# A change to a kernel

A Trainium2 kernel in Tile for eight cores. Each change is traced through the code before it is run; then its result is given, and at the end why.

## The inputs

From the reference program:

~~~python
kernel_name = 'mk_adj_preln_d1_adj_r2_890202'
_drawn_inputs = setup_float32
def setup_float32(seed: int=0):
    np.random.seed(seed)
    _w = jnp.asarray
    def _rec_inputs():
        import jax
        import jax.numpy as jnp
        _gk = jax.random.key(0)
        x = -0.0005207 + 1.001 * jax.random.normal(jax.random.fold_in(_gk, 1), (8192, 128), jnp.float32)
        _a = jax.random.bernoulli(jax.random.fold_in(_gk, 2), 0.000976562, (8192, 8192))
        _a = jnp.logical_or(_a, jnp.swapaxes(_a, -1, -2))
        _a = jnp.logical_or(_a, jnp.eye(8192, dtype=bool))
        _af = _a.astype(jnp.float32)
        _af = _af * jax.random.uniform(jax.random.fold_in(_gk, 3), (8192, 8192), jnp.float32, 0.05, 1)
        adj = _af
        return (x, adj)
    x, adj = _rec_inputs()
    def _L0_gnn_setup():
        import jax, jax.numpy as jnp
        import numpy as np
        N = 8192
        IN_DIM = 128
        OUT_DIM = 128
        def _message(X, A, W):
            deg = jnp.sum(A, axis=1, keepdims=True)
            A_norm = A / jnp.where(deg > 0, deg, 1.0)
            return A_norm @ X @ W
        key = jax.random.key(0)
        k1, k2, k3, k4 = jax.random.split(key, 4)
        X = jax.random.normal(k1, (N, IN_DIM), dtype=jnp.float32)
        A = jax.random.uniform(k2, (N, N), dtype=jnp.float32)
        W_in = jax.random.normal(k3, (IN_DIM, OUT_DIM), dtype=jnp.float32) / np.sqrt(IN_DIM)
        W_out = jax.random.normal(k4, (IN_DIM, OUT_DIM), dtype=jnp.float32) / np.sqrt(IN_DIM)
        return {'X': X, 'A': A, 'W_in': W_in, 'W_out': W_out}
    _L0_gnn_all = _L0_gnn_setup()
    _L0_gnn_in = {k: v for k, v in _L0_gnn_all.items() if k in ('W_in', 'W_out')}
    del _L0_gnn_all
    return {'x': x, 'adj': adj, 'L0_gnn_W_in': _L0_gnn_in['W_in'], 'L0_gnn_W_out': _L0_gnn_in['W_out']}
def setup_float32(seed=0):
    import zlib
    import numpy as np
    out = dict(_drawn_inputs(seed))
    spreads = {}
    factors = {}
    for name, (base, spread) in spreads.items():
        noise = np.random.default_rng([zlib.crc32(name.encode()), seed]).standard_normal(out[name].shape)
        drawn = base * np.exp(spread * noise) if base else spread * noise
        out[name] = jnp.asarray(drawn.astype(out[name].dtype))
    for name, factor in factors.items():
        out[name] = (out[name] * factor).astype(out[name].dtype)
    return out
def setup_inputs():
    return {k: jnp.asarray(v).astype(jnp.bfloat16) for k, v in setup_float32(0).items()}
~~~

## The kernel

This version passes the check below.

~~~python
import concourse.bass as bass
import concourse.tile as tile
from concourse import mybir
from concourse.masks import make_identity
from contextlib import ExitStack
FP32 = mybir.dt.float32
BF16 = mybir.dt.bfloat16
U32 = mybir.dt.uint32
ALU = mybir.AluOpType
ACTF = mybir.ActivationFunctionType
GROUPS = [list(range(8))]
EPS = 1e-5
W = 130
RING = 6
def input_shard_spec():
    return {}
def kernel(tc, ins, outs):
    nc = tc.nc
    x, adj = ins["x"], ins["adj"]
    w_in, w_out = ins["L0_gnn_W_in"], ins["L0_gnn_W_out"]
    out = outs[0]
    with ExitStack() as es:
        const = es.enter_context(tc.tile_pool(name="const", bufs=1))
        lpool = es.enter_context(tc.tile_pool(name="lpool", bufs=RING))
        tpool = es.enter_context(tc.tile_pool(name="tpool", bufs=2))
        spool = es.enter_context(tc.tile_pool(name="spool", bufs=2))
        zpool = es.enter_context(tc.tile_pool(name="zpool", bufs=2))
        ps = es.enter_context(
            tc.tile_pool(name="ps", bufs=1, space=bass.MemoryType.PSUM)
        )
        pid = nc.sync.partition_id()
        pid_act = nc.scalar.partition_id()
        xs = const.tile([128, 4, 256], BF16, name="xs")
        xv = x[:, :].rearrange("(g k c q s) d -> c k g q (s d)", g=4, k=4, c=8, s=2)
        def load_x(eng, core, k):
            eng.dma_start(
                out=xs[:, k, :],
                in_=xv[bass.ds(core, 1), k, :, :, :].rearrange("o g q e -> (o g) q e"),
            )
        wi = const.tile([128, 128], BF16, name="wi")
        wo = const.tile([128, 128], BF16, name="wo")
        epst = const.tile([128, 1], FP32, name="epst")
        nc.gpsimd.memset(epst[:], EPS)
        warm = const.tile([128, 1], FP32, name="warm")
        load_x(nc.sync, pid, 0)
        load_x(nc.scalar, pid_act, 1)
        nc.scalar.activation(warm[:], epst[:], ACTF.Sqrt)
        av = adj[:, :].rearrange(
            "(a t c r s) (g k j) -> c t k g r s a j", a=4, t=4, c=8, s=2, g=4, k=4
        )
        lt = {}
        def load(kp, t2, behind=None):
            t = lpool.tile([128, 2, 4, 512], BF16, name="lt")
            lt[kp, t2] = t
            for g in range(4):
                last = nc.sync.dma_start(
                    out=t[32 * g : 32 * g + 32, :, :, :],
                    in_=av[bass.ds(pid, 1), t2, kp, g, :, :, :, :].rearrange(
                        "o r s a j -> (o r) s a j"
                    ),
                )
                if behind is not None:
                    follow(last, behind, "the first exchange goes ahead of the loads")
                    behind = None
        gran = [(kp, t2) for kp in range(4) for t2 in range(4)]
        load(*gran[0])
        load_x(nc.sync, pid, 2)
        load_x(nc.sync, pid, 3)
        idle = const.tile([128, 512], BF16, name="idle")
        nc.vector.memset(idle[:], 0.0)
        pw = ps.tile([128, 512], FP32, name="m")
        for _ in range(10):
            nc.tensor.matmul(
                pw[:], lhsT=idle[:, 0:128], rhs=idle[:], start=True, stop=True
            )
        ident = const.tile([128, 128], BF16, name="ident")
        make_identity(nc, ident[:])
        sel = const.tile([128, 4, 4, 32], BF16, name="sel")
        for g in range(4):
            nc.gpsimd.tensor_copy(
                sel[:, :, g, :], ident[:].rearrange("p (a r) -> p a r", a=4)
            )
        nc.gpsimd.dma_start(out=wi[:], in_=w_in[:, :])
        nc.gpsimd.dma_start(out=wo[:], in_=w_out[:, :])
        gall = const.tile([128, 4, 8, 2 * W], BF16, name="gall")
        zrecv = [const.tile([128, 8, 256], BF16, name=f"zrecv{k}") for k in range(4)]
        oall = const.tile([128, 4, 8, 256], BF16, name="oall")
        cs = [const.tile([128, 8, 2, 1 + (k == 3)], FP32, name=f"cs{k}") for k in range(4)]
        crecv = [
            const.tile([128, 8, 2, 1 + (k == 3)], FP32, name=f"crecv{k}") for k in range(4)
        ]
        cc = es.enter_context(
            tc.collective(
                replica_groups=GROUPS,
                shared_outs=[gall[:], *[z[:] for z in zrecv], oall[:], *[c[:] for c in crecv]],
                sems=16,
            )
        )
        st = const.tile([128, 8, 6], FP32, name="st")
        mv = const.tile([128, 8, 2], FP32, name="mv")
        rstd = const.tile([128, 8], FP32, name="rstd")
        hh = spool.tile([128, 2, 8, 128], BF16, name="scr")
        hn, hT = hh[:, 0, :, :], hh[:, 1, :, :]
        h4 = const.tile([128, 4, 8, 128], BF16, name="h4")
        gmine = const.tile([128, 4, 2, W], BF16, name="gmine")
        nc.gpsimd.memset(gmine[:, :, :, 128:130], 1.0)
        def stats(kp):
            for t in (2 * kp, 2 * kp + 1):
                d0 = 128 * (t % 2)
                nc.vector.bn_stats(st[:, t, :], xs[:, kp, d0 : d0 + 128])
            for t in (2 * kp, 2 * kp + 1):
                nc.vector.bn_aggr(mv[:, t, :], st[:, t, :])
        def root(t0, t1):
            nc.scalar.activation(
                rstd[:, t0:t1], mv[:, t0:t1, 1], ACTF.Sqrt, bias=epst[:]
            )
        def recip(t0, t1):
            nc.vector.reciprocal(rstd[:, t0:t1], rstd[:, t0:t1])
        def scale(kp, eng):
            for t in (2 * kp, 2 * kp + 1):
                d0 = 128 * (t % 2)
                eng.tensor_scalar(
                    hn[:, t, :],
                    xs[:, kp, d0 : d0 + 128],
                    mv[:, t, 0:1],
                    rstd[:, t : t + 1],
                    op0=ALU.subtract,
                    op1=ALU.mult,
                )
        pts, phs, pgs = {}, {}, {}
        def turn(kp):
            pts[kp] = ps.tile([128, 2, 128], BF16, name="y1")
            for s in range(2):
                nc.tensor.transpose(pts[kp][:, s, :], hn[:, 2 * kp + s, :], ident[:])
        def spread(kp, a2, bank):
            ph = ps.tile([128, 2, 256], FP32, name=bank)
            phs[kp, a2] = ph
            for aa in range(2):
                nc.tensor.matmul(
                    ph[:, aa, :],
                    lhsT=sel[:, 2 * a2 + aa, :, :].rearrange("p g r -> p (g r)"),
                    rhs=hn[:, 2 * kp : 2 * kp + 2, :].rearrange("p t d -> p (t d)"),
                    start=True,
                    stop=True,
                )
        def keep_columns(kp):
            nc.scalar.activation(hT[:, 2 * kp : 2 * kp + 2, :], pts[kp][:], ACTF.Relu)
        def keep_rows(kp, a2, on_dve=False):
            dst = h4[:, 2 * a2 : 2 * a2 + 2, 2 * kp : 2 * kp + 2, :].rearrange(
                "p a t d -> p a (t d)"
            )
            if on_dve:
                nc.vector.tensor_scalar(dst, phs[kp, a2][:], 0.0, None, op0=ALU.max)
            else:
                nc.scalar.activation(dst, phs[kp, a2][:], ACTF.Relu)
        def project(kp):
            pgs[kp] = ps.tile([128, 2, 128], FP32, name="y1")
            for s in range(2):
                nc.tensor.matmul(
                    pgs[kp][:, s, :],
                    lhsT=hT[:, 2 * kp + s, :],
                    rhs=wi[:],
                    start=True,
                    stop=True,
                )
            return nc.scalar.copy(gmine[:, kp, :, 0:128], pgs[kp][:])
        def follow(later, earlier, reason):
            tc.add_manual_dep(
                later.ins,
                earlier.ins.name,
                mybir.DependencyInfo(
                    mybir.DependencyClass.Sync, mybir.DependencyReason.DATA
                ),
                reason=reason,
            )
        def send_g(kp, behind=None):
            inc = cc.remote_dma_broadcast_einops(
                gall[:, kp, :, :],
                gmine[:, kp, :, :].rearrange("p s w -> p (s w)"),
                remote_sem=cc.sems[kp],
                repeat="R p f -> S p R f",
            )
            if behind is not None:
                follow(cc.last_trigger, behind, "the first loads go ahead of the exchange")
            cc.wait_inc(cc.sems[kp], inc, acquire=[gall[:, kp, :, :]])
        zb = {}
        tt = {}
        zs = {}
        yb = [None] * 3
        junk_a = const.tile([128, 1024], BF16, name="junk_a")
        junk_v = [const.tile([128, 512], BF16, name=f"junk_v{i}") for i in range(2)]
        xo = const.tile([128, 8, 128], FP32, name="xo")
        omine = const.tile([128, 4, 256], BF16, name="omine")
        slot_of = {0: (2, 0), 1: (2, 1), 2: (0, 0), 3: (0, 1), 4: (1, 0), 5: (1, 1), 6: (0, 2), 7: (1, 2)}
        def y_of(i):
            bank, slot = slot_of[i]
            return yb[bank][:, slot, :]
        def do_z(kp, t2, ss=(0, 1)):
            if t2 == 0 and ss[0] == 0:
                zb[kp] = [ps.tile([128, 512], FP32, name=f"z{g}") for g in range(4)]
                zs[kp] = zpool.tile([128, 8, 256], BF16, name="zs")
            for s in ss:
                for a in range(4):
                    for g in range(4):
                        nc.tensor.matmul(
                            zb[kp][g][:],
                            lhsT=h4[32 * g : 32 * g + 32, a, 2 * t2 + s, :],
                            rhs=lt[kp, t2][32 * g : 32 * g + 32, s, a, :],
                            start=(t2 == 0 and s == 0 and a == 0),
                            stop=(t2 == 3 and s == 1 and a == 3),
                            tile_position=(32 * g, 0),
                        )
        def evac_z(kp):
            for g in range(4):
                dst = zs[kp][:, :, 64 * g : 64 * g + 64]
                src = zb[kp][g][:].rearrange("p (c j) -> p c j", c=8)
                if kp < 3 or g % 2:
                    nc.scalar.copy(dst, src)
                else:
                    nc.vector.tensor_copy(dst, src)
        def do_t(kp, t2):
            if t2 == 0:
                tt[kp] = tpool.tile([128, 8, 1024, 2], BF16, name="tt")
            src = (
                lt[kp, t2][:]
                .rearrange("p s a j -> p (s a j)")
                .bitcast(U32)
                .rearrange("p (a b c) -> p b a c", a=8, b=8)
            )
            dst = (
                tt[kp][:]
                .rearrange("p b i s -> p (b i s)")
                .bitcast(U32)
                .rearrange("p (b t a r) -> p t b a r", b=8, t=4, a=8)
            )
            for b in range(0, 8, 4):
                done = nc.vector.transpose(dst[:, t2, b : b + 4, :, :], src[:, b : b + 4, :, :])
            return done
        halved = {}
        def rows_of(kp, h):
            return (0, 1024) if kp < 3 else (512 * h, 512 * h + 512)
        def halve(kp, bs, h=0):
            i0, i1 = rows_of(kp, h)
            half = (i1 - i0) // 2
            for b in bs:
                f = spool.tile([128, 512, 2], FP32, name="scr")
                nc.gpsimd.tensor_tensor(
                    f[:, 0:half, :],
                    tt[kp][:, b, i0 : i0 + half, :],
                    tt[kp][:, b, i0 + half : i1, :],
                    op=ALU.add,
                )
                halved[kp, b, h] = f[:, 0:half, :]
        def sum_on_act(kp, bs, h=0):
            i0, i1 = rows_of(kp, h)
            for b in bs:
                src = halved.get((kp, b, h), tt[kp][:, b, i0:i1, :])
                for s in range(2):
                    nc.scalar.activation(
                        junk_a[:, 0 : src.shape[1]],
                        src[:, :, s],
                        ACTF.Copy,
                        accum_out=cs[kp][:, b, s, h : h + 1],
                    )
        def sum_on_dve(kp, bs, h=0):
            i0, i1 = rows_of(kp, h)
            half = (i1 - i0) // 2
            for b in bs:
                for s in range(2):
                    nc.vector.scalar_tensor_tensor(
                        junk_v[s][:, 0:half],
                        tt[kp][:, b, i0 : i0 + half, s],
                        1.0,
                        tt[kp][:, b, i0 + half : i1, s],
                        op0=ALU.mult,
                        op1=ALU.add,
                        accum_out=cs[kp][:, b, s, h : h + 1],
                    )
        def send_z(kp):
            inc = cc.remote_dma_broadcast_einops(
                zrecv[kp][:],
                zs[kp][:],
                remote_sem=cc.sems[4 + kp],
                rearrange="R p S f -> S p R f",
            )
            cc.wait_inc(cc.sems[4 + kp], inc, acquire=[zrecv[kp][:]])
        def send_c(kp):
            inc = cc.remote_dma_broadcast_einops(
                crecv[kp][:].rearrange("p c s h -> p c (s h)"),
                cs[kp][:].rearrange("p c s h -> p c (s h)"),
                remote_sem=cc.sems[12 + kp],
                rearrange="R p S f -> S p R f",
            )
            cc.wait_inc(cc.sems[12 + kp], inc, acquire=[crecv[kp][:]])
        def do_y(kp, t2, tiles=(0, 1)):
            if yb[0] is None:
                for i in range(3):
                    yb[i] = ps.tile([128, 3, 129], FP32, name=f"y{i}")
            for i in [2 * t2 + n for n in tiles]:
                for b in range(8):
                    for s in range(2):
                        nc.tensor.matmul(
                            y_of(i),
                            lhsT=tt[kp][:, b, 128 * i : 128 * i + 128, s],
                            rhs=gall[:, kp, b, s * W : s * W + 129],
                            start=(kp == 0 and b == 0 and s == 0 and slot_of[i][1] == 0),
                            stop=(kp == 3 and b == 7 and s == 1),
                            skip_group_check=True,
                        )
        def guarded_reciprocal(dst, src, low):
            nc.vector.tensor_scalar(low, src, 0.0, None, op0=ALU.is_le)
            nc.vector.scalar_tensor_tensor(
                dst, src, 0.0, low, op0=ALU.max, op1=ALU.add
            )
            nc.vector.reciprocal(dst, dst)
        rc = const.tile([128, 8], FP32, name="rc")
        rr = const.tile([128, 8], FP32, name="rr")
        low = const.tile([128, 8], FP32, name="low")
        cdeg = const.tile([128, 8], FP32, name="cdeg")
        def do_rc(kp):
            two = slice(2 * kp, 2 * kp + 2)
            cr, axis = crecv[kp][:].rearrange("p c s h -> p s c h"), mybir.AxisListType.XY
            nc.vector.tensor_reduce(cdeg[:, two], cr, axis=axis, op=ALU.add)
            guarded_reciprocal(rc[:, two], cdeg[:, two], low[:, two])
        zsum = const.tile([128, 3, 256], BF16, name="zsum")
        f2 = const.tile([128, 2, 256], FP32, name="f2")
        def reduce_z(kp):
            zr = zrecv[kp]
            f4 = spool.tile([128, 4, 256], FP32, name="scr")
            nc.gpsimd.tensor_tensor(
                f4[:], zr[:, 0:4, :], zr[:, 4:8, :], op=ALU.add
            )
            nc.gpsimd.tensor_tensor(f2[:], f4[:, 0:2, :], f4[:, 2:4, :], op=ALU.add)
            nc.gpsimd.tensor_tensor(
                zsum[:, kp, :], f2[:, 0, :], f2[:, 1, :], op=ALU.add
            )
        def do_xo(kp):
            pz = ps.tile([128, 2, 128], FP32, name="m")
            parts = [zrecv[kp][:, c, :] for c in range(8)]
            if kp < 3:
                parts = [zsum[:, kp, :]]
            for s in range(2):
                for c, part in enumerate(parts):
                    nc.tensor.matmul(
                        pz[:, s, :],
                        lhsT=part.rearrange("p (m s) -> p s m", s=2)[:, s, :],
                        rhs=wo[:],
                        start=(c == 0),
                        stop=(c == len(parts) - 1),
                    )
            for s in range(2):
                nc.vector.scalar_tensor_tensor(
                    xo[:, 2 * kp + s, :],
                    pz[:, s, :],
                    rc[:, 2 * kp + s : 2 * kp + s + 1],
                    xs[:, kp, 128 * s : 128 * s + 128],
                    op0=ALU.mult,
                    op1=ALU.add,
                )
        ov = out[:, :].rearrange("(g k c q s) d -> k g q c (s d)", g=4, k=4, c=8, s=2)
        def finish(kp):
            two = slice(2 * kp, 2 * kp + 2)
            if kp == 3:
                for i in (6, 7):
                    guarded_reciprocal(
                        rr[:, i : i + 1], y_of(i)[:, 128:129], low[:, i : i + 1]
                    )
            else:
                bank, slot = slot_of[2 * kp]
                guarded_reciprocal(
                    rr[:, two], yb[bank][:, slot : slot + 2, 128], low[:, two]
                )
            for s in range(2):
                i = 2 * kp + s
                nc.vector.scalar_tensor_tensor(
                    omine[:, kp, 128 * s : 128 * s + 128],
                    y_of(i)[:, 0:128],
                    rr[:, i : i + 1],
                    xo[:, i, :],
                    op0=ALU.mult,
                    op1=ALU.add,
                )
            inc = cc.remote_dma_broadcast_einops(
                oall[:, kp, :, :],
                omine[:, kp, :],
                remote_sem=cc.sems[8 + kp],
                repeat="R p f -> S p R f",
            )
            cc.wait_inc(cc.sems[8 + kp], inc, acquire=[oall[:, kp, :, :]])
            for g in range(4):
                (nc.scalar if kp == 3 and g % 2 else nc.sync).dma_start(
                    out=ov[kp, g, :, :, :], in_=oall[32 * g : 32 * g + 32, kp, :, :]
                )
        es.enter_context(
            tc.manual_schedule(
                engines={
                    mybir.EngineType.PE,
                    mybir.EngineType.DVE,
                    mybir.EngineType.Activation,
                    mybir.EngineType.Pool,
                }
            )
        )
        def step_sums(kp):
            halve(kp, (4, 5))
            sum_on_act(kp, (2,))
            evac_z(kp)
            send_z(kp)
            halve(kp, (6, 7))
            sum_on_dve(kp, (0, 1))
            sum_on_act(kp, (4, 3, 5, 6, 7))
            reduce_z(kp)
            send_c(kp)
        stats(0)
        root(0, 2)
        stats(1)
        root(2, 4)
        recip(0, 2)
        scale(0, nc.vector)
        recip(2, 4)
        scale(1, nc.vector)
        turn(0)
        keep_columns(0)
        spread(0, 0, "y0")
        spread(0, 1, "m")
        first = project(0)
        keep_rows(0, 0)
        keep_rows(0, 1, True)
        send_g(0)
        load(*gran[1], behind=first)
        for n in range(2, 16):
            load(*gran[n])
        turn(1)
        spread(1, 0, "y0")
        spread(1, 1, "m")
        keep_columns(1)
        keep_rows(1, 0)
        keep_rows(1, 1)
        do_t(0, 0)
        do_z(0, 0, (0,))
        project(1)
        do_z(0, 0, (1,))
        stats(2)
        stats(3)
        root(4, 8)
        recip(4, 8)
        scale(2, nc.vector)
        scale(3, nc.vector)
        do_y(0, 0)
        turn(2)
        spread(2, 0, "y0")
        spread(2, 1, "m")
        keep_columns(2)
        keep_rows(2, 0)
        keep_rows(2, 1)
        do_t(0, 1)
        do_z(0, 1)
        project(2)
        spread(3, 0, "m")
        keep_rows(3, 0)
        do_y(0, 1, (0,))
        turn(3)
        spread(3, 1, "m")
        keep_columns(3)
        keep_rows(3, 1)
        do_y(0, 1, (1,))
        project(3)
        send_g(1, do_t(0, 2))
        do_z(0, 2)
        do_t(0, 3)
        do_z(0, 3)
        do_y(0, 2)
        do_y(0, 3)
        step_sums(0)
        send_g(2, do_t(1, 0))
        do_t(1, 1)
        do_z(1, 0)
        do_z(1, 1)
        do_y(1, 0)
        do_y(1, 1)
        do_t(1, 2)
        send_g(3, do_t(1, 3))
        do_z(1, 2)
        do_z(1, 3)
        step_sums(1)
        do_y(1, 2)
        do_y(1, 3)
        do_t(2, 0)
        do_t(2, 1)
        do_z(2, 0)
        do_z(2, 1)
        do_z(2, 2)
        do_t(2, 2)
        do_t(2, 3)
        do_z(2, 3)
        step_sums(2)
        do_y(2, 0)
        do_y(2, 1)
        do_t(3, 0)
        do_t(3, 1)
        do_rc(0)
        do_xo(0)
        do_z(3, 0)
        do_z(3, 1)
        do_t(3, 2)
        sum_on_dve(3, (0, 1, 2, 3))
        sum_on_act(3, (4, 5, 6, 7))
        do_z(3, 2)
        do_rc(1)
        do_xo(1)
        do_t(3, 3)
        do_z(3, 3)
        evac_z(3)
        send_z(3)
        do_y(3, 0)
        sum_on_dve(3, (0, 1, 2, 3), 1)
        sum_on_act(3, (4, 5, 6, 7), 1)
        send_c(3)
        do_rc(2)
        do_xo(2)
        finish(0)
        do_y(3, 1)
        finish(1)
        do_y(2, 2)
        do_y(3, 2)
        finish(2)
        do_y(2, 3)
        do_rc(3)
        do_xo(3)
        do_y(3, 3)
        finish(3)
~~~

## The check

Each version is built for the chip and then run in the instruction-level simulator with its race detector on. The run must end, and the outputs must be finite and agree with the reference within bounds. A version can fail by a data race, a semaphore race, a deadlock, NaN or inf, wrong values, a read of memory that it has not written, or a refusal by the build. The simulator fills memory that was never written with NaN and refuses most reads of bytes that still belong to an earlier tile. Tile gives a tile its slot at its first write; tiles of one tag take their slots in the order in which the code first writes them, while other ready work may be reordered; a deadlock over slots is found when the kernel is built.

## Change 1, to the kernel above

~~~diff
--- before.py
+++ after.py
@@ -23,7 +23,7 @@
         const = es.enter_context(tc.tile_pool(name="const", bufs=1))
         lpool = es.enter_context(tc.tile_pool(name="lpool", bufs=RING))
         tpool = es.enter_context(tc.tile_pool(name="tpool", bufs=2))
-        spool = es.enter_context(tc.tile_pool(name="spool", bufs=2))
+        spool = es.enter_context(tc.tile_pool(name="spool", bufs=3))
         zpool = es.enter_context(tc.tile_pool(name="zpool", bufs=2))
         ps = es.enter_context(
             tc.tile_pool(name="ps", bufs=1, space=bass.MemoryType.PSUM)
@@ -358,7 +358,7 @@
                     op1=ALU.add,
                 )
         ov = out[:, :].rearrange("(g k c q s) d -> k g q c (s d)", g=4, k=4, c=8, s=2)
-        def finish(kp):
+        def finish_sum(kp):
             two = slice(2 * kp, 2 * kp + 2)
             if kp == 3:
                 for i in (6, 7):
@@ -370,6 +370,7 @@
                 guarded_reciprocal(
                     rr[:, two], yb[bank][:, slot : slot + 2, 128], low[:, two]
                 )
+        def finish(kp):
             for s in range(2):
                 i = 2 * kp + s
                 nc.vector.scalar_tensor_tensor(
@@ -402,14 +403,17 @@
             )
         )
         def step_sums(kp):
-            halve(kp, (4, 5))
-            sum_on_act(kp, (2,))
+            halve(kp, (5, 6))
+            sum_on_act(kp, (3,))
             evac_z(kp)
             send_z(kp)
-            halve(kp, (6, 7))
-            sum_on_dve(kp, (0, 1))
-            sum_on_act(kp, (4, 3, 5, 6, 7))
-            reduce_z(kp)
+            if kp == 2:
+                reduce_z(1)
+            halve(kp, (7,))
+            sum_on_dve(kp, (0, 1, 2))
+            sum_on_act(kp, (5, 4, 6, 7))
+            if kp != 1:
+                reduce_z(kp)
             send_c(kp)
         stats(0)
         root(0, 2)
@@ -498,13 +502,14 @@
         do_y(2, 1)
         do_t(3, 0)
         do_t(3, 1)
+        do_z(3, 0)
+        do_z(3, 1)
+        do_y(2, 2)
+        do_t(3, 2)
         do_rc(0)
         do_xo(0)
-        do_z(3, 0)
-        do_z(3, 1)
-        do_t(3, 2)
-        sum_on_dve(3, (0, 1, 2, 3))
-        sum_on_act(3, (4, 5, 6, 7))
+        sum_on_dve(3, (0, 1, 2))
+        sum_on_act(3, (3, 4, 5, 6, 7))
         do_z(3, 2)
         do_rc(1)
         do_xo(1)
@@ -513,19 +518,25 @@
         evac_z(3)
         send_z(3)
         do_y(3, 0)
-        sum_on_dve(3, (0, 1, 2, 3), 1)
+        finish_sum(0)
+        sum_on_dve(3, (0, 1), 1)
         sum_on_act(3, (4, 5, 6, 7), 1)
-        send_c(3)
         do_rc(2)
         do_xo(2)
         finish(0)
         do_y(3, 1)
+        finish_sum(1)
         finish(1)
-        do_y(2, 2)
+        sum_on_dve(3, (2, 3), 1)
+        send_c(3)
         do_y(3, 2)
+        finish_sum(2)
         finish(2)
-        do_y(2, 3)
+        do_y(2, 3, (0,))
+        do_y(3, 3, (0,))
         do_rc(3)
         do_xo(3)
-        do_y(3, 3)
+        do_y(2, 3, (1,))
+        do_y(3, 3, (1,))
+        finish_sum(3)
         finish(3)
~~~

### Trace

1. The diff, hunk by hunk.
 - `spool` goes from `bufs=2` to `bufs=3`: tag `scr` in SBUF gets one more slot.
 - `finish` is split. `finish_sum(kp)` keeps the reciprocals into `rr`; `finish(kp)` keeps the output and its broadcast on `cc.sems[8 + kp]`.
 - `step_sums`: halved blocks become 5, 6, 7; DVE takes 0, 1, 2; ACT takes 3, 5, 4, 6, 7. `reduce_z(1)` moves into the step for kp=2.
 - Tail: `do_z(3, 0)`, `do_z(3, 1)` and `do_y(2, 2)` move earlier, and block 3 of `sum_on_dve(3, ...)` goes to ACT.
 - Last hunk: the second-half DVE sums split into (0, 1) and (2, 3), `send_c(3)` moves behind `finish(1)`, and `do_y(2, 3)` and `do_y(3, 3)` are taken tile by tile.

2. Bytes of one `scr` slot, per partition. `hh` is 2·8·128·2 = 4096. `f` is 512·2·4 = 4096. `f4` is 4·256·4 = 4096. The third slot costs 4096 bytes. Is there room? The whole sum is needed, because the ring and `tt` are large.

3. Pool `const`, small tiles rounded to 32 bytes.
 - xs 2048; wi and wo 512; epst and warm 64; idle 1024; ident 256; sel 1024. Subtotal 4928.
 - gall 4·8·260·2 = 16640; zrecv 4·4096 = 16384; oall 16384. Subtotal 54336.
 - cs 3·64 + 128 = 320; crecv 320; st 192; mv 64; rstd 32. Subtotal 55264.
 - h4 8192; gmine 4·2·130·2 = 2080; junk_a 2048; junk_v 2048. Subtotal 69632.
 - xo 4096; omine 2048; rc, rr, low, cdeg 128; zsum 1536; f2 2048. Total 79488.
 These tiles have distinct names, hence distinct tags, so none shares a slot.

4. The other SBUF pools.
 - lpool: 2·4·512·2 = 8192, times 6 = 49152.
 - tpool: 8·1024·2·2 = 32768, times 2 = 65536.
 - zpool: 8·256·2 = 4096, times 2 = 8192.
 - spool: 8192 before, 12288 after.
 Before: 79488 + 49152 + 65536 + 8192 + 8192 = 210560. After: 214656.

5. The limit. The Trainium skill's SBUF page gives 224 KiB active per partition, less 16 KiB of DMA-descriptor scratch, about 208 KiB usable: 229376 − 16384 = 212992 bytes. The old total leaves 2432 bytes. The new total is 1664 bytes over. This kernel issues DMAs from GpSimd (`nc.gpsimd.dma_start(out=wi[:], ...)`), so the descriptor ring is in use.

6. Could the sum be too high? The 32-byte rounding adds only 56 bytes, for epst and warm; the other sizes are already multiples of 32. Dropping it leaves the total over. All five SBUF pools are entered on one `ExitStack`, and none is closed before the end, so no pool's space returns for another. Anything hidden in `make_identity` or `tc.collective` could only add. The page writes "≈208", so some doubt stays over the exact constant, but the old total does not contradict it. The finding is an overflow at allocation.

7. The remaining places, as if space sufficed. Blocks summed in a step: DVE 0, 1, 2; ACT 3, 5, 4, 6, 7; each of 0 to 7 once. Halved blocks 5, 6, 7 are all read by ACT through `halved.get`. For kp=3, half 0 has DVE 0–2 and ACT 3–7; half 1 has DVE 0, 1, then 2, 3, and ACT 4–7. `send_c(3)` comes after the last of them in the code, so every `cs[3]` byte is written.

8. Does the `scr` order close a cycle? With slots A, B, C: hh A; step 0 gives f5 B, f6 C, f7 A, f4 B. Step 1 gives f5 C, f6 A, f7 B. Step 2 gives f5 C, f6 A, f4 of `reduce_z(1)` B, then come f7 and f4 of `reduce_z(2)`. The f7 of step 2 needs a slot that is free again: that of the f4 of `reduce_z(1)`, after Pool's second add, or that of f5, after ACT's sum of block 5 from the same step. ACT reaches it after the sum of block 3 and `evac_z`, neither of which waits for f7. No cycle.

9. Is `zsum` written before use? `reduce_z(0)`, `reduce_z(1)` and `reduce_z(2)` all precede `do_xo(0)` in the code; `zsum[:, 1, :]` is written in step 2 and first read by `do_xo(1)`. `zrecv[1]` was sent in step 1, so Pool's wait there is met by peers without their step 2.

10. PSUM. `do_y(2, 2)` now runs before `do_y(3, 2)` by a longer stretch; tiles 4 and 5 accumulate in bank `y1` slots 0 and 1, with `start` only at kp=0. Tiles 6 and 7 lie in slot 2 of `y0` and `y1`, whose bits were cleared by the slot-0 start. `do_y(3, 3, (0,))` follows `do_y(2, 3, (0,))`, so both contributions are added before `finish_sum(3)`. The DVE reads of a bank beside later PE writes to it are serialized by the bank dependency of the framework.

11. `rr` between `finish_sum(0)` and `finish(0)`: `do_rc(2)` writes columns 4 and 5 of `rc`, `cdeg` and `low`, not `rr`. Each of `finish_sum(0)` to `finish_sum(3)` precedes its `finish`. The names agree.

12. Does moving `send_c(3)` behind `finish(1)` hang the cores? The waits in `finish(0)` and `finish(1)` need the peers' same broadcasts, which depend on `crecv` 0 and 1, `zrecv` 0 and 1 and `do_y(3, 0)`, `do_y(3, 1)`. `do_rc(2)` and `do_xo(2)` ahead of them need exchange 2, sent earlier. None needs `crecv[3]`. `do_rc(3)` still follows `send_c(3)`. It closes.

13. Weighing. The new order of sums, exchanges and accumulations holds at every place traced. The one fault found is the third 4096-byte slot, which takes the total to 214656 against 212992 bytes. It is independent of schedule and is met during the build. The doubt is only whether the usable size is the stated 208 KiB. The forecast is a refusal for lack of SBUF space.

Verdict before the run: the build refuses it (chance of passing: 27 in 100).

### Result

The version was refused by the build.

~~~text
ValueError: Not enough space for pool "zpool" with 8 kb per partition, max_allocated=0 in MemoryType.SB. There was 6.21875 kb per partition left
Pool allocated at kernel.py:34
~~~

## Trying a fix

Steps 4 and 5 found this fault. `spool` with `bufs=3` leaves 6.21875 kb, or 6368 bytes, for the 8192 of `zpool`: 1824 short, against 1664 in the trace. Folding the second sum of `reduce_z` back into `f4` removes `f2`, frees 2048 bytes and keeps the third slot.

~~~diff
--- before.py
+++ after.py
@@ -324,5 +324,4 @@
             guarded_reciprocal(rc[:, two], cdeg[:, two], low[:, two])
         zsum = const.tile([128, 3, 256], BF16, name="zsum")
-        f2 = const.tile([128, 2, 256], FP32, name="f2")
         def reduce_z(kp):
             zr = zrecv[kp]
@@ -331,7 +330,9 @@
                 f4[:], zr[:, 0:4, :], zr[:, 4:8, :], op=ALU.add
             )
-            nc.gpsimd.tensor_tensor(f2[:], f4[:, 0:2, :], f4[:, 2:4, :], op=ALU.add)
             nc.gpsimd.tensor_tensor(
-                zsum[:, kp, :], f2[:, 0, :], f2[:, 1, :], op=ALU.add
+                f4[:, 0:2, :], f4[:, 0:2, :], f4[:, 2:4, :], op=ALU.add
+            )
+            nc.gpsimd.tensor_tensor(
+                zsum[:, kp, :], f4[:, 0, :], f4[:, 1, :], op=ALU.add
             )
         def do_xo(kp):
~~~

The 2048 bytes freed exceed the 1824 missing, so `zpool` fits with 224 bytes over. The in-place add reads and writes the same elements of `f4` at the same offsets, and all three adds stay on Pool in the same precision. `f4` is held for one more Pool instruction, which closes no cycle over `scr`. The risks are a small allocation beyond the 224 bytes, or a fault in the new order that the refusal hid. Chance of passing: 85 in 100.

The patched version passed the check.

The run confirms that all pools now fit and that the reordered sums and exchanges pass the check; the patched version was not run on a chip. The patch cures the fault and keeps the whole change, third `scr` slot included. It gives up only the separate `f2`, so `f4` stays in use through the third add. No hunk was tested alone, and nothing printed shows another place to mend.

## Why change 1 failed

All pools open together must fit in one partition's space; the rule comes from the message, the usable size, approximate there, from the Trainium skill's SBUF page. Before the change `spool` was one 4096-byte slot smaller, so `zpool` fitted with 2272 bytes over, and that slack protected the passing kernel.

On a chip. The build refuses this version, so no program exists and nothing reaches a chip.

The trace in hindsight. The forecast was right, by the right cause: steps 2 to 5, adding every printed tile in bytes.

Step 4's "After: 214656" is right for the printed tiles, but the message implies 160 bytes more against the same limit. Step 5's "1664 bytes over" should be 1824, and its "leaves 2432 bytes" 2272. The 160 bytes come from outside the printed tiles: another allocation, or a usable figure that much smaller.

Step 6's doubt about the exact constant is settled to that extent: the space left is smaller than the trace reckoned, not larger. Steps 7 to 12 named no second fault, and the patched version, which keeps that reordering, passed.

To carry over. When a change raises `bufs` on a pool of a nearly full kernel, add all pools in bytes per partition, including single-slot tiles such as `f2`, and compare the added slot with the slack left before the change.
